# Prologue of the fused block: FFN weight preparation split into a vector stage and a transpose stage, and interleaved with batch 0's projections and first score maxima

A Trainium2 kernel in Tile, reviewed for correctness before it was run.

## The reference

~~~python
import numpy as np
import jax
import jax.numpy as jnp
def _softmax(x, axis=-1):
    return jax.nn.softmax(x, axis=axis)
def _gelu(x):
    return jax.nn.gelu(x, approximate=True)
def _silu(x):
    return jax.nn.silu(x)
def _sigmoid(x):
    return jax.nn.sigmoid(x)
def _layernorm(x, axis=-1, eps=1e-05):
    m = jnp.mean(x, axis=axis, keepdims=True)
    v = jnp.var(x, axis=axis, keepdims=True)
    return (x - m) / jnp.sqrt(v + eps)
def _scatter_add(tgt, idx, src, axis=0):
    return tgt.at[idx].add(src)
def _segment_sum(src, seg, n):
    return jax.ops.segment_sum(src, seg, n)
kernel_name = 'mk_seq_preln_d1_jaxref_r2_746ca2'
def setup_inputs(seed: int=0):
    np.random.seed(seed)
    _w = jnp.asarray
    def _L0_attn_setup():
        import jax, jax.numpy as jnp
        import numpy as np
        B, S, E, H = (2, 1024, 512, 16)
        HD = E // H
        LAMBDA_INIT = 0.8
        EPS = 1e-06
        key = jax.random.key(seed)
        ks = jax.random.split(key, 8)
        return {'x': jax.random.normal(ks[0], (B, S, E), dtype=jnp.float32), 'w_qkv': jax.random.normal(ks[1], (E, 3 * E), dtype=jnp.float32) * E ** (-0.5), 'wo': jax.random.normal(ks[2], (E, E), dtype=jnp.float32) * E ** (-0.5), 'lambda_q1': jax.random.normal(ks[3], (HD,), dtype=jnp.float32) * 0.1, 'lambda_q2': jax.random.normal(ks[4], (HD,), dtype=jnp.float32) * 0.1, 'lambda_k1': jax.random.normal(ks[5], (HD,), dtype=jnp.float32) * 0.1, 'lambda_k2': jax.random.normal(ks[6], (HD,), dtype=jnp.float32) * 0.1, 'norm_w': jnp.ones((H, HD), dtype=jnp.float32)}
    _L0_attn_in = _L0_attn_setup()
    def _L0_ffn_setup():
        import jax, jax.numpy as jnp
        import numpy as np
        def _bitlinear(x, w_latent):
            scale = jax.lax.stop_gradient(jnp.clip(jnp.mean(jnp.abs(w_latent), axis=1, keepdims=True), 1e-05, None))
            tern = jnp.clip(jnp.round(w_latent / scale), -1.0, 1.0)
            w = w_latent + jax.lax.stop_gradient(tern - w_latent)
            return x @ (w * scale).T
        key = jax.random.key(seed)
        ks = jax.random.split(key, 6)
        dim, hidden, rank = (512, 2048, 16)
        B, S = (4, 2048)
        x = jax.random.normal(ks[0], (B, S, dim), dtype=jnp.float32)
        w_fc = 0.02 * jax.random.normal(ks[1], (hidden, dim), dtype=jnp.float32)
        w_proj = 0.02 * jax.random.normal(ks[2], (dim, hidden), dtype=jnp.float32)
        u = 0.02 * jax.random.normal(ks[3], (hidden, rank), dtype=jnp.float32)
        v = 0.02 * jax.random.normal(ks[4], (rank, dim), dtype=jnp.float32)
        fast_b = jax.random.normal(ks[5], (rank, rank), dtype=jnp.float32)
        gate = jnp.float32(0.05)
        return {'x': x, 'fast_b': fast_b, 'w_fc': w_fc, 'w_proj': w_proj, 'u': u, 'v': v, 'gate': gate}
    _L0_ffn_in = _L0_ffn_setup()
    _d = {'L0_attn_x': _L0_attn_in['x'], 'L0_attn_w_qkv': _L0_attn_in['w_qkv'], 'L0_attn_wo': _L0_attn_in['wo'], 'L0_attn_lambda_q1': _L0_attn_in['lambda_q1'], 'L0_attn_lambda_q2': _L0_attn_in['lambda_q2'], 'L0_attn_lambda_k1': _L0_attn_in['lambda_k1'], 'L0_attn_lambda_k2': _L0_attn_in['lambda_k2'], 'L0_attn_norm_w': _L0_attn_in['norm_w'], 'L0_ffn_fast_b': _L0_ffn_in['fast_b'], 'L0_ffn_w_fc': _L0_ffn_in['w_fc'], 'L0_ffn_w_proj': _L0_ffn_in['w_proj'], 'L0_ffn_u': _L0_ffn_in['u'], 'L0_ffn_v': _L0_ffn_in['v'], 'L0_ffn_gate': _L0_ffn_in['gate']}
    _x0 = _d['L0_attn_x']
    _d['L0_attn_x'] = jax.random.normal(jax.random.fold_in(jax.random.key(seed), 1), (8, 1024, 512), dtype=_x0.dtype)
    del _x0
    return _d
def reference(L0_attn_x, L0_attn_w_qkv, L0_attn_wo, L0_attn_lambda_q1, L0_attn_lambda_q2, L0_attn_lambda_k1, L0_attn_lambda_k2, L0_attn_norm_w, L0_ffn_fast_b, L0_ffn_w_fc, L0_ffn_w_proj, L0_ffn_u, L0_ffn_v, L0_ffn_gate):
    def _L0_attn_ref(x, w_qkv, wo, lambda_q1, lambda_q2, lambda_k1, lambda_k2, norm_w):
        import jax, jax.numpy as jnp
        import numpy as np
        B, S, E, H = (2, 1024, 512, 16)
        HD = E // H
        LAMBDA_INIT = 0.8
        EPS = 1e-06
        b, s, e = x.shape
        qkv = x @ w_qkv
        q, k, v = jnp.split(qkv, 3, axis=-1)
        def to_heads(t):
            return t.reshape(b, s, H, HD).transpose(0, 2, 1, 3)
        q, k, v = (to_heads(q), to_heads(k), to_heads(v))
        q1, q2 = jnp.split(q, 2, axis=-1)
        k1, k2 = jnp.split(k, 2, axis=-1)
        scale = 1.0 / jnp.sqrt(jnp.asarray(HD, dtype=x.dtype))
        a1 = jax.nn.softmax(jnp.einsum('bhsd,bhtd->bhst', q1, k1) * scale, axis=-1)
        a2 = jax.nn.softmax(jnp.einsum('bhsd,bhtd->bhst', q2, k2) * scale, axis=-1)
        lam = jnp.exp(jnp.dot(lambda_q1, lambda_k1)) - jnp.exp(jnp.dot(lambda_q2, lambda_k2)) + LAMBDA_INIT
        a = a1 - lam * a2
        out = jnp.einsum('bhst,bhtd->bhsd', a, v)
        rms = jnp.sqrt(jnp.mean(out * out, axis=-1, keepdims=True) + EPS)
        out_n = out / rms * norm_w[None, :, None, :] * (1.0 - LAMBDA_INIT)
        out_cat = out_n.reshape(b, H * s, HD)
        out_final = out_cat.transpose(0, 2, 1).reshape(b, s, e)
        return out_final @ wo
    def _L0_ffn_ref(x, fast_b, w_fc, w_proj, u, v, gate):
        import jax, jax.numpy as jnp
        import numpy as np
        def _bitlinear(x, w_latent):
            scale = jax.lax.stop_gradient(jnp.clip(jnp.mean(jnp.abs(w_latent), axis=1, keepdims=True), 1e-05, None))
            tern = jnp.clip(jnp.round(w_latent / scale), -1.0, 1.0)
            w = w_latent + jax.lax.stop_gradient(tern - w_latent)
            return x @ (w * scale).T
        h = _bitlinear(x, w_fc) + gate * (x @ v.T @ fast_b.T @ u.T)
        r = jnp.maximum(h, 0.0)
        return _bitlinear(r * r, w_proj)
    x = L0_attn_x
    x = x + _L0_attn_ref(_layernorm(x, axis=-1), L0_attn_w_qkv, L0_attn_wo, L0_attn_lambda_q1, L0_attn_lambda_q2, L0_attn_lambda_k1, L0_attn_lambda_k2, L0_attn_norm_w)
    x = x + _L0_ffn_ref(_layernorm(x, axis=-1), L0_ffn_fast_b, L0_ffn_w_fc, L0_ffn_w_proj, L0_ffn_u, L0_ffn_v, L0_ffn_gate)
    return x
_drawn_inputs = setup_inputs
def setup_inputs(seed=0):
    import zlib
    import numpy as np
    out = dict(_drawn_inputs(seed))
    spreads = {'L0_attn_norm_w': (1.0, 0.2)}
    factors = {'L0_attn_lambda_q1': 2.892,
     'L0_attn_lambda_k1': 5.667,
     'L0_attn_lambda_k2': 3.179,
     'L0_ffn_fast_b': 8.0,
     'L0_ffn_u': 8.0,
     'L0_ffn_v': 8.0}
    for name, (base, spread) in spreads.items():
        noise = np.random.default_rng([zlib.crc32(name.encode()), seed]).standard_normal(out[name].shape)
        drawn = base * np.exp(spread * noise) if base else spread * noise
        out[name] = jnp.asarray(drawn.astype(out[name].dtype))
    for name, factor in factors.items():
        out[name] = (out[name] * factor).astype(out[name].dtype)
    return out
~~~

## The kernel before

This version passed the check below.

~~~python
from contextlib import ExitStack
import concourse.bass as bass
import concourse.tile as tile
from concourse import mybir
from concourse.masks import make_identity
from concourse._compat import with_exitstack
F32 = mybir.dt.float32
F32R = mybir.dt.float32r
AF = mybir.ActivationFunctionType
ALU = mybir.AluOpType
AX = mybir.AxisListType
ET = mybir.EngineType
PSUM = bass.MemoryType.PSUM
DRAM = bass.MemoryType.DRAM
P = 128
LN_EPS = 1e-5
RMS_EPS = 1e-6
LAMBDA_INIT = 0.8
@with_exitstack
def attention_phase(
    ctx, tc, consts, x, w_qkv, wo, lq1, lq2, lk1, lk2, norm_w, x1_dram, dpool, big, prep,
):
    nc = tc.nc
    B, S, E = x.shape
    H, HD = norm_w.shape
    KC = E // P
    NS = S // P
    NHP = H // 2
    HS = S // 2
    SCALE = float(HD) ** -0.5
    NU = B * H * 2
    ident, neg_half = consts
    wpool = ctx.enter_context(tc.tile_pool(name="a_w", bufs=1))
    wqk = big.tile([P, KC, 2 * E], F32, tag="wqk", name="wqk")
    wv = wpool.tile([P, KC, E], F32, name="wv")
    wo_sb = wpool.tile([P, KC, E], F32, name="wo_sb")
    nw = wpool.tile([P, NHP], F32, name="nw")
    one_nlam = wpool.tile([P, 1], F32, name="one_nlam")
    ones = wpool.tile([P, HD], F32, name="ones")
    nc.gpsimd.memset(ones, 1.0)
    one2 = wpool.tile([P, P], F32R, name="one2")
    nms = [wpool.tile([P, HS], F32R, name=f"nms{i}") for i in range(3)]
    for t in (one2, *nms):
        nc.gpsimd.memset(t.bitcast(F32), 0.0)
    for sm in range(2):
        nc.gpsimd.memset(one2[64 * sm : 64 * sm + 2, :].bitcast(F32), 1.0)
    p_x = ctx.enter_context(tc.tile_pool(name="a_x", bufs=4))
    p_pc = ctx.enter_context(tc.tile_pool(name="a_pc", bufs=2))
    p_tk = ctx.enter_context(tc.tile_pool(name="a_tk", bufs=3))
    p_tq = ctx.enter_context(tc.tile_pool(name="a_tq", bufs=5))
    p_s = ctx.enter_context(tc.tile_pool(name="a_s", bufs=4))
    ps_mx = ctx.enter_context(tc.tile_pool(name="a_ps_mx", bufs=3, space=PSUM))
    ps_1 = ctx.enter_context(tc.tile_pool(name="a_ps_1", bufs=4, space=PSUM))
    ps_acc = ctx.enter_context(tc.tile_pool(name="a_ps_acc", bufs=1, space=PSUM))
    wsrc = w_qkv.rearrange("(kc p) n -> p kc n", p=P)
    def constants(stage):
        lam_in = stage.tile([P, 4, HD], F32, name="lam_in")
        for i, src in enumerate((lq1, lq2, lk1, lk2)):
            nc.sync.dma_start(lam_in[:, i, :], src.partition_broadcast(P))
        lam_pr = stage.tile([P, 2, HD], F32, name="lam_pr")
        nc.vector.tensor_mul(lam_pr, lam_in[:, 0:2, :], lam_in[:, 2:4, :])
        lam_s = stage.tile([P, 2], F32, name="lam_s")
        nc.vector.tensor_reduce(lam_s, lam_pr, AX.X, ALU.add)
        lam_e = stage.tile([P, 2], F32, name="lam_e")
        nc.scalar.activation(lam_e, lam_s, AF.Exp)
        nc.vector.tensor_sub(one_nlam, lam_e[:, 1:2], lam_e[:, 0:1])
        nc.vector.tensor_scalar_add(one_nlam, one_nlam, -LAMBDA_INIT)
        nc.vector.memset(one_nlam[0:64, :], 1.0)
        nw_in = stage.tile([P, NHP], F32, name="nw_in")
        for i in range(4):
            nc.sync.dma_start(
                nw_in[HD * i : HD * i + HD, :],
                norm_w.rearrange("(a h) d -> h d a", h=2)[i // 2],
            )
        nc.vector.tensor_scalar_mul(nw, nw_in, 1.0 - LAMBDA_INIT)
    hT_of, v_of, qk_of, og_of = {}, {}, {}, {}
    def one_bank():
        return ps_1.tile([P, 512], F32, tag="one", name="one")
    def begin_batch(b):
        hT_of[b] = big.tile([P, KC, S], F32, tag="hT", name="hT")
        v_of[b] = big.tile([P, NS, E], F32, tag="v", name="v", bufs=2)
        qk_of[b] = dpool.tile([2, E, 4, S], F32, tag="qk", name="qk", bufs=2)
    def norm_stats(b, t):
        xs = p_x.tile([P, E], F32, tag="x", name="xs")
        nc.sync.dma_start(xs, x[b, t * P : (t + 1) * P])
        bs = p_s.tile([P, 6], F32, tag="bs", name="bs")
        mv = p_s.tile([P, 2], F32, tag="mv", name="mv")
        nc.vector.bn_stats(bs, xs)
        nc.vector.bn_aggr(mv, bs)
        rs = p_s.tile([P, 1], F32, tag="rs", name="rs")
        nc.gpsimd.tensor_scalar(rs, mv[:, 1:2], LN_EPS, 1.0, ALU.add, ALU.mult)
        nc.gpsimd.tensor_tensor(rs, rs, neg_half[:, 0:1], ALU.pow)
        nb = p_s.tile([P, 1], F32, tag="nb", name="nb")
        nc.gpsimd.tensor_scalar(nb, mv[:, 0:1], rs, -1.0, ALU.mult, ALU.mult)
        return xs, nb, rs
    def norm_apply(xs, nb, rs):
        nc.scalar.activation(xs, xs, AF.Identity, bias=nb, scale=rs)
        return xs
    def turn_tile(b, t, xs):
        tr = one_bank()
        for kc in range(KC):
            nc.tensor.transpose(tr[:, kc * P : (kc + 1) * P], xs[:, kc * P : (kc + 1) * P], ident)
        return lambda: nc.scalar.copy(
            hT_of[b][:, :, t * P : (t + 1) * P], tr.rearrange("p (k t) -> p k t", k=KC)
        )
    def value_tile(b, c):
        pv = one_bank()
        for kc in range(KC):
            nc.tensor.matmul(
                pv, hT_of[b][:, kc, c * P : (c + 1) * P], wv[:, kc, :],
                start=(kc == 0), stop=(kc == KC - 1),
            )
        return lambda: nc.scalar.copy(v_of[b][:, c, :], pv)
    def project(b, which, blk, half):
        ps = one_bank()
        c0 = which * E + blk * P
        tok = slice(half * HS, half * HS + HS)
        for kc in range(KC):
            nc.tensor.matmul(
                ps, wqk[:, kc, c0 : c0 + P], hT_of[b][:, kc, tok],
                start=(kc == 0), stop=(kc == KC - 1),
            )
        def post():
            by = SCALE if which == 0 else 1.0
            pc = p_pc.tile([P, 2, HS], F32R, tag="pc", name="pc")
            nc.scalar.activation(pc[:, 0, :], ps, AF.Copy, scale=by)
            nc.vector.scalar_tensor_tensor(
                pc[:, 1, :], ps, by, pc[:, 0, :].bitcast(F32), ALU.mult, ALU.subtract
            )
            dst = qk_of[b][which, blk * P : (blk + 1) * P, :, tok]
            for i in range(2):
                four = dst[:, i::2, :] if which == 0 else dst[:, 2 * i : 2 * i + 2, :]
                nc.sync.dma_start(four, pc.bitcast(F32))
        return post
    tk_of, tq_of = {}, {}
    def stack(b, which, h):
        return qk_of[b][which, h * HD : (h + 1) * HD].rearrange("r i t -> (r i) t")
    def load_keys(g):
        tk_of[g] = p_tk.tile([P, S], F32R, tag="tk", name="tk")
        nc.sync.dma_start(tk_of[g].bitcast(F32), stack(g // H, 1, g % H))
    def load_queries(u):
        b, h = divmod(u // 2, H)
        cols = slice((u % 2) * HS, (u % 2) * HS + HS)
        tq_of[u] = p_tq.tile([P, HS], F32R, tag="tq", name="tq")
        nc.sync.dma_start(tq_of[u].bitcast(F32), stack(b, 0, h)[:, cols])
    nm_of, nm2_of = {}, {}
    def max_scores(u, i):
        c, kh = divmod(i, 2)
        if i == 0:
            nm_of[u] = p_s.tile([P, 2, 2, 4], F32, tag="nm", name="nm", bufs=2)
        mx = [ps_mx.tile([P, 512], F32, tag="mx", name="mx") for _ in range(2)]
        for sm in range(2):
            rows = slice(64 * sm, 64 * sm + 64)
            nc.tensor.matmul(
                mx[sm], tq_of[u][rows, c * P : (c + 1) * P],
                tk_of[u // 2][rows, kh * 512 : kh * 512 + 512], start=True, stop=True,
            )
        def post():
            for sm in range(2):
                nc.vector.tensor_reduce(
                    nm_of[u][:, kh, sm, c : c + 1], mx[sm], AX.X, ALU.max, negate=True
                )
            if i == 7:
                nm = nm_of.pop(u)
                nm2_of[u] = p_s.tile([P, 8], F32, tag="nm2", name="nm2", bufs=2)
                nc.vector.tensor_reduce(
                    nm2_of[u], nm.rearrange("p k s c -> p (s c) k"), AX.X, ALU.min
                )
        return post
    def max_turn(u):
        tr = one_bank()
        nc.tensor.transpose(tr[0:8, 0:P], nm2_of.pop(u), ident)
        def post():
            mt = p_s.tile([8, 2, P], F32R, tag="mt", name="mt", bufs=2)
            nc.vector.tensor_copy(mt[:, 0, :], tr[0:8, 0:P])
            nc.vector.tensor_sub(mt[:, 1, :], tr[0:8, 0:P], mt[:, 0, :].bitcast(F32))
            md = dpool.tile([2, 4, 2, P], F32, tag="md", name="md", bufs=4)
            nc.sync.dma_start(md.rearrange("s c a t -> (s c) a t"), mt.bitcast(F32))
            for sm in range(2):
                nc.sync.dma_start(
                    nms[u % 3][64 * sm : 64 * sm + 2].bitcast(F32)
                    .rearrange("a (c t) -> a c t", c=4),
                    md[sm].rearrange("c a t -> a c t"),
                )
        return post
    e_of, es_of, acc_of, avs_of = {}, {}, {}, {}
    def exp_scores(u, kc):
        if kc % 2 == 0:
            e_of[u, kc // 2] = p_e.tile([P, 2, 2, HS], F32, tag="e", name="e")
        e = e_of[u, kc // 2]
        st = [one_bank() for _ in range(2)]
        for w, m, cols in (
            (one2, nms[u % 3], slice(0, P)),
            (tk_of[u // 2], tq_of[u], slice(kc * P, (kc + 1) * P)),
        ):
            for sm in range(2):
                rows = slice(64 * sm, 64 * sm + 64)
                nc.tensor.matmul(
                    st[sm], w[rows, cols], m[rows, :], start=(w is one2), stop=(w is not one2)
                )
        for sm in range(2):
            nc.scalar.activation(e[:, kc % 2, sm, :], st[sm], AF.Exp)
    def light(u):
        return u >= NU - 2 * H
    def add_up(u, kc):
        e = e_of[u, kc // 2]
        if kc == 2:
            es_of[u] = p_es.tile([P, 2, 2, HS], F32, tag="es", name="es")
            nc.gpsimd.tensor_add(es_of[u], e_of[u, 0], e)
        elif kc == 4 or kc == 6 and not light(u):
            nc.gpsimd.tensor_add(es_of[u], es_of[u], e)
    def quarters(out, w, e, start, stop):
        for g in range(4):
            nc.tensor.matmul(
                out[32 * g : 32 * g + 32, :], w,
                e[:, g // 2, (g % 2) * (HS // 2) : (g % 2 + 1) * (HS // 2)],
                start=start, stop=stop,
            )
    def values(u, kc):
        b, h = divmod(u // 2, H)
        if kc == 0:
            acc_of[u] = ps_acc.tile([P, HS // 2], F32, tag="acc", name="acc")
        quarters(
            acc_of[u], v_of[b][:, kc, h * HD : (h + 1) * HD], e_of[u, kc // 2][:, kc % 2],
            kc == 0, kc == NS - 1,
        )
    def evict(u):
        avs_of[u] = p_s.tile([P, 2, HS // 2], F32, tag="avs", name="avs", bufs=3)
        nc.scalar.activation(avs_of[u][:, 0, :], acc_of.pop(u), AF.Copy, scale=one_nlam)
    def sums(u):
        ps = one_bank()
        es = es_of.pop(u)
        parts = [t[:, i] for t in ((es, e_of[u, 3]) if light(u) else (es,)) for i in range(2)]
        for i, part in enumerate(parts):
            quarters(ps[:, 0 : HS // 2], ones, part, i == 0, i == len(parts) - 1)
        return lambda: nc.scalar.copy(avs_of[u][:, 1, :], ps[:, 0 : HS // 2])
    def heads_out(u):
        avs = avs_of.pop(u)
        to = one_bank()
        for i in range(2):
            for c in range(2):
                nc.tensor.transpose(
                    to[:, (2 * i + c) * P : (2 * i + c + 1) * P],
                    avs[:, i, c * P : (c + 1) * P], ident,
                )
        def post():
            parts = to.rearrange("p (i c s a d) -> p i s c a d", i=2, c=2, s=2, a=2)
            rc = p_s.tile([P, 2, 2, 2], F32, tag="rc", name="rc")
            for sm in range(2):
                nc.vector.reciprocal(rc[:, sm], parts[:, 1, sm, :, :, 0])
            o12 = p_s.tile([P, 2, 2, 2, HD], F32, tag="o12", name="o12", bufs=2)
            for sm in range(2):
                nc.vector.tensor_mul(
                    o12[:, sm], parts[:, 0, sm],
                    rc[:, sm].rearrange("p c (a o) -> p c a o", o=1)
                    .to_broadcast([P, 2, 2, HD]),
                )
            n = u // 4
            if u % 4 == 0:
                og_of[n] = p_o.tile([P, 4, P], F32, tag="og", name="og")
            col = (u % 4) * HD
            og = og_of[n][:, :, col : col + HD]
            nc.gpsimd.tensor_add(
                og.rearrange("p (a c) d -> p c a d", a=2), o12[:, 0], o12[:, 1]
            )
        return post
    sq_of, ss_of = {}, {}
    def rms_squares(n):
        sq_of[n] = p_y.tile([P, 4, P], F32, tag="sq", name="sq")
        nc.scalar.activation(sq_of[n], og_of[n], AF.Square)
    def rms_sums(n):
        ss_of[n] = p_s.tile([P, 16], F32, tag="ss", name="ss")
        nc.vector.tensor_reduce(
            ss_of[n], sq_of.pop(n).rearrange("p c (g d) -> p (c g) d", d=HD), AX.X, ALU.add
        )
    def rms_apply(n):
        og, ss = og_of[n], ss_of.pop(n)
        nc.gpsimd.tensor_scalar(ss, ss, 1.0 / HD, RMS_EPS, ALU.mult, ALU.add)
        nc.gpsimd.tensor_tensor(ss, ss, neg_half[:, 0:16], ALU.pow)
        og_g = og.rearrange("p c (g d) -> p (c g) d", d=HD)
        nc.gpsimd.tensor_mul(
            og_g, og_g, ss.rearrange("p (g o) -> p g o", o=1).to_broadcast([P, 16, HD])
        )
    def output_rows(n):
        b, hp = divmod(n, NHP)
        xr = p_y.tile([P, E], F32, tag="xr", name="xr")
        rows = x[b].rearrange("(d r) e -> r d e", d=HD)
        for r in range(4):
            nc.sync.dma_start(xr[32 * r : 32 * r + 32, :], rows[4 * hp + r])
        py = one_bank()
        for c in range(KC):
            nc.tensor.matmul(
                py, og_of[n][:, c, :], wo_sb[:, c, :],
                start=(c == 0), stop=(c == KC - 1),
            )
        def post():
            y = p_y.tile([P, E], F32, tag="y", name="y")
            nc.vector.scalar_tensor_tensor(y, py, nw[:, hp : hp + 1], xr, ALU.mult, ALU.add)
            nc.sync.dma_start(x1_dram[n], y)
        return post
    def prepare(b):
        stats, tiles = {}, {}
        def start():
            begin_batch(b)
            stats[0] = norm_stats(b, 0)
        def advance(t):
            post = turn_tile(b, t, tiles.pop(t)) if t >= 0 else None
            if 0 <= t + 2 < NS:
                tiles[t + 2] = norm_apply(*stats.pop(t + 2))
            if t + 3 < NS:
                stats[t + 3] = norm_stats(b, t + 3)
            return post
        steps = [start] + [lambda t=t: advance(t) for t in range(-2, NS)]
        for blk in range(E // P):
            for which in range(2):
                for half in range(2):
                    steps.append(lambda w=which, k=blk, f=half: project(b, w, k, f))
            steps += [lambda c=c: value_tile(b, c) for c in (2 * blk, 2 * blk + 1)]
        return steps
    AHEAD = 16
    def whole(step):
        post = step()
        if post:
            post()
    engines = {ET.PE, ET.Activation, ET.DVE, ET.Pool}
    with tc.tile_pool(name="a_stage", bufs=1) as stage, tc.manual_schedule(engines=engines):
        begin_batch(0)
        stats = [norm_stats(0, t) for t in range(4)]
        nc.sync.dma_start(wqk, wsrc[:, :, : 2 * E])
        for t in range(NS):
            turn_tile(0, t, norm_apply(*stats[t]))()
            if t + 4 < NS:
                stats.append(norm_stats(0, t + 4))
        nc.gpsimd.dma_start(wv, wsrc[:, :, 2 * E :])
        nc.gpsimd.dma_start(wo_sb, wo.rearrange("(kc p) n -> p kc n", p=P))
        constants(stage)
        others = prep.steps(stage, lambda: ps_mx.tile([P, 512], F32, tag="mx", name="tr"))
        steps = prepare(0)[NS + 3 :]
        heads = len(steps) - AHEAD
        for i, step in enumerate(steps):
            whole(step)
            while len(others) * len(steps) > prep.count * (len(steps) - 1 - i):
                others.pop(0)()
            if i == heads - 1:
                load_keys(0)
                load_queries(0)
            if i >= heads and (i - heads) % 2 == 1:
                um, im = divmod(i - heads - 1, NS)
                if im == 0:
                    if um % 2 == 1:
                        load_keys(um // 2 + 1)
                    load_queries(um + 1)
                max_scores(um, im)()
                max_scores(um, im + 1)()
                if im == 0 and um > 0:
                    whole(lambda: max_turn(um - 1))
    p_e = ctx.enter_context(tc.tile_pool(name="a_e", bufs=5))
    p_es = ctx.enter_context(tc.tile_pool(name="a_es", bufs=2))
    p_o = ctx.enter_context(tc.tile_pool(name="a_o", bufs=3))
    p_y = ctx.enter_context(tc.tile_pool(name="a_y", bufs=1))
    fill, later = [], {}
    done = None
    with tc.manual_schedule(engines=engines):
        for s in range(0, NS * NU + 2, 2):
            u, kc = divmod(s, NS)
            um, im = divmod(s + AHEAD, NS)
            if done is not None:
                evict(done)
                done = None
            if u > NU - 2 * H and kc == 0:
                prep.fetch()
            if um < NU:
                if im == 0 and um + 1 < NU:
                    if um % 2 == 1:
                        load_keys(um // 2 + 1)
                    load_queries(um + 1)
                max_scores(um, im)()
            if u < NU:
                if u % (2 * H) == 0 and kc == 0:
                    assert not fill
                    fill = prepare(u // (2 * H) + 1) if u + 2 * H < NU else []
                exp_scores(u, kc)
                exp_scores(u, kc + 1)
                add_up(u, kc)
            reduce = max_scores(um, im + 1) if um < NU else None
            posts = []
            if fill and (kc == 0 or kc == 4 and u % (2 * H) >= H and u % 4 == 0):
                posts.append(fill.pop(0)())
            if kc == 0 and um <= NU:
                posts.append(max_turn(um - 1))
            if kc == 0 and 2 <= u <= NU + 1:
                posts.append(heads_out(u - 2))
                if u % 4 == 1:
                    n = u // 4 - 1
                    later[u, 6] = lambda n=n: rms_squares(n)
                    later[u + 1, 0] = lambda n=n: rms_sums(n)
                    later[u + 1, 2] = lambda n=n: rms_apply(n)
                    later[u + 2, 4] = lambda n=n: output_rows(n)
            if (u, kc) in later:
                posts.append(later.pop((u, kc))())
            if 1 <= u <= NU and kc == (2 if light(u - 1) else 6):
                posts.append(sums(u - 1))
            if reduce:
                reduce()
            if 2 <= s < NS * NU + 2:
                uv, kv = divmod(s - 2, NS)
                values(uv, kv)
                values(uv, kv + 1)
                if kv == NS - 2:
                    done = uv
            for post in posts:
                if post:
                    post()
        evict(done)
    prep.fetch_rest()
    n = NU // 4 - 1
    whole(lambda: sums(NU - 1))
    whole(lambda: heads_out(NU - 1))
    for step in (*later.values(), *(lambda f=f: f(n) for f in (rms_squares, rms_sums, rms_apply, output_rows))):
        whole(step)
class FfnWeights:
    def __init__(self, tc, ident, dpool, cpool, big, fast_b, w_fc, w_proj, u, v, gate):
        self.tc, self.nc, self.ident, self.big = tc, tc.nc, ident, big
        self.inputs = fast_b, w_fc, w_proj, u, v, gate
        self.HID, self.R = u.shape
        self.E = E = w_fc.shape[1]
        self.KC, self.NJ = E // P, self.HID // P
        self.s_fc = cpool.tile([P, self.NJ], F32, name="s_fc")
        self.s_pr = cpool.tile([P, E], F32, name="s_pr")
        self.wfc_d = dpool.tile([P, self.KC, self.HID], F32, name="wfc_d")
        self.wpr_d = dpool.tile([P, self.NJ, E], F32, name="wpr_d")
        self.us_d = dpool.tile([P, self.HID], F32, name="us_d")
        self.m1_d = dpool.tile([P, 2, self.KC, 4 * self.R], F32, name="m1_d")
        self.wfc, self.wpr = [], []
        self.fetches = None
    def ternary(self, pool, w, width, scale, tag):
        nc = self.nc
        sc = pool.tile([P, 2], F32, tag="sc", name="sc", bufs=4)
        t = pool.tile([P, width], F32, tag=f"t{tag}", name="t", bufs=2)
        nc.scalar.activation(t, w, AF.Abs, accum_out=scale)
        nc.vector.tensor_scalar(scale, scale, 1.0 / width, 1e-5, ALU.mult, ALU.max)
        nc.vector.tensor_scalar_mul(sc[:, 0:1], scale, 0.5)
        nc.vector.tensor_scalar_mul(sc[:, 1:2], scale, -0.5)
        nc.vector.tensor_scalar(t, w, sc[:, 1:2], None, ALU.is_lt)
        nc.vector.scalar_tensor_tensor(t, w, sc[:, 0:1], t, ALU.is_gt, ALU.subtract)
        return t
    def steps(self, pool, bank):
        nc, ident, KC, NJ, E, HID, R = (
            self.nc, self.ident, self.KC, self.NJ, self.E, self.HID, self.R
        )
        fast_b, w_fc, w_proj, u, v, gate = self.inputs
        state = {}
        def load_fc(j):
            w = pool.tile([P, E], F32, tag="wf", name="wf", bufs=3)
            nc.sync.dma_start(w, w_fc[j * P : (j + 1) * P, :])
            state["f", j] = w
        def fc(j):
            if j == 0:
                load_fc(0)
                load_fc(1)
            if j + 2 < NJ:
                load_fc(j + 2)
            t = self.ternary(pool, state.pop(("f", j)), E, self.s_fc[:, j : j + 1], "f")
            if j % 2 == 0:
                state["wt"] = pool.tile([P, KC, 2 * P], F32, tag="wt", name="wt", bufs=2)
            tr = bank()
            for kc in range(KC):
                nc.tensor.transpose(tr[:, kc * P : (kc + 1) * P], t[:, kc * P : (kc + 1) * P], ident)
            nc.scalar.copy(
                state["wt"][:, :, (j % 2) * P : (j % 2 + 1) * P],
                tr.rearrange("p (k h) -> p k h", k=KC),
            )
            if j % 2 == 1:
                nc.sync.dma_start(self.wfc_d[:, :, (j - 1) * P : (j + 1) * P], state["wt"])
        def load_pr(i):
            w = pool.tile([P, HID], F32, tag="wp", name="wp", bufs=1)
            nc.sync.dma_start(w, w_proj[i * P : (i + 1) * P, :])
            state["p", i] = w
        def proj_tern(i):
            if i == 0:
                load_pr(0)
            if i + 1 < KC:
                load_pr(i + 1)
            if i == 0:
                state["sc4"] = pool.tile([P, KC], F32, name="sc4")
            state["t"] = self.ternary(
                pool, state.pop(("p", i)), HID, state["sc4"][:, i : i + 1], "p"
            )
        def proj_turn(i, half):
            t = state["t"]
            wq = pool.tile([P, NJ // 2, P], F32, tag="wq", name="wq", bufs=2)
            for jj in range(2):
                tr = bank()
                for a in range(4):
                    j = 8 * half + 4 * jj + a
                    nc.tensor.transpose(
                        tr[:, a * P : (a + 1) * P], t[:, j * P : (j + 1) * P], ident
                    )
                nc.scalar.copy(
                    wq[:, 4 * jj : 4 * jj + 4, :], tr.rearrange("p (a h) -> p a h", a=4)
                )
            nc.sync.dma_start(
                self.wpr_d[:, 8 * half : 8 * half + 8, i * P : (i + 1) * P], wq
            )
            if half == 1:
                scb = pool.tile([P, P], F32, tag="scb", name="scb")
                nc.vector.tensor_copy(scb, state["sc4"][:, i : i + 1].to_broadcast([P, P]))
                pb = bank()
                nc.tensor.matmul(pb[:, 0:P], scb, ident, start=True, stop=True)
                nc.scalar.copy(self.s_pr[:, i * P : (i + 1) * P], pb[:, 0:P])
        def rows_u():
            g_sb = pool.tile([P, 1], F32, name="g_sb")
            nc.sync.dma_start(g_sb, gate.partition_broadcast(P))
            u_sb = pool.tile([P, NJ, R], F32, name="u_sb")
            nc.sync.dma_start(u_sb, u.rearrange("(j p) r -> p j r", p=P))
            rs_fc = pool.tile([P, NJ], F32, name="rs_fc")
            nc.vector.reciprocal(rs_fc, self.s_fc)
            nc.vector.tensor_scalar_mul(rs_fc, rs_fc, g_sb)
            nc.vector.tensor_mul(
                u_sb, u_sb, rs_fc.rearrange("p (j o) -> p j o", o=1).to_broadcast([P, NJ, R])
            )
            uh = pool.tile([P, NJ, R], F32R, name="uh")
            nc.vector.tensor_copy(uh, u_sb)
            ur = pool.tile([P, NJ, P], F32, tag="tp", name="ur", bufs=2)
            nc.gpsimd.memset(ur, 0.0)
            for i in range(2):
                nc.vector.tensor_copy(ur[:, :, 32 * i : 32 * i + R], uh.bitcast(F32))
                nc.vector.tensor_sub(ur[:, :, 32 * i + R : 32 * i + 2 * R], u_sb, uh.bitcast(F32))
            state["ur"] = ur
        def turn_u(jj):
            tr = bank()
            for a in range(4):
                nc.tensor.transpose(
                    tr[:, a * P : (a + 1) * P], state["ur"][:, 4 * jj + a, :], ident
                )
            us = pool.tile([P, 512], F32, tag="us", name="us", bufs=2)
            nc.scalar.copy(us, tr)
            nc.sync.dma_start(self.us_d[:, jj * 512 : (jj + 1) * 512], us)
        def low():
            fb_sb = pool.tile([R, R], F32, name="fb_sb")
            nc.sync.dma_start(fb_sb, fast_b)
            v_sb = pool.tile([R, E], F32, name="v_sb")
            nc.sync.dma_start(v_sb, v)
            fbT = pool.tile([R, R], F32, name="fbT")
            pf = bank()
            nc.tensor.matmul(pf[0:R, 0:R], fb_sb, ident[0:R, 0:R], start=True, stop=True)
            nc.vector.tensor_copy(fbT, pf[0:R, 0:R])
            pm = bank()
            for kc in range(KC):
                nc.tensor.matmul(
                    pm[:, kc * R : (kc + 1) * R], v_sb[:, kc * P : (kc + 1) * P], fbT,
                    start=True, stop=True,
                )
            m1 = pool.tile([P, KC, 4, R], F32, name="m1")
            for i in range(4):
                nc.vector.tensor_copy(
                    m1[:, :, i, :], pm[:, 0 : KC * R].rearrange("p (k r) -> p k r", k=KC)
                )
            m1f = m1.rearrange("p k a r -> p k (a r)")
            hl = pool.tile([P, 2, KC, 4 * R], F32R, name="hl")
            nc.vector.tensor_copy(hl[:, 0], m1f)
            nc.vector.tensor_sub(hl[:, 1], m1f, hl[:, 0].bitcast(F32))
            nc.sync.dma_start(self.m1_d, hl.bitcast(F32))
        todo = [lambda j=j: fc(j) for j in range(NJ)]
        for i in range(KC):
            todo.append(lambda i=i: proj_tern(i))
            todo += [lambda i=i, h=h: proj_turn(i, h) for h in range(2)]
        todo.append(rows_u)
        todo += [lambda jj=jj: turn_u(jj) for jj in range(NJ // 4)]
        todo.append(low)
        self.count = len(todo)
        return todo
    def half(self, kind, i):
        nc, KC, NJ, E, HID = self.nc, self.KC, self.NJ, self.E, self.HID
        loads = []
        if kind == "fc":
            t = self.big.tile([P, KC, HID // 2], F32R, tag=("wqk", "hT")[i], name="wfc")
            self.wfc.append(t)
            src = self.wfc_d[:, :, i * HID // 2 : (i + 1) * HID // 2]
            for kc in range(KC):
                loads.append(lambda kc=kc: nc.sync.dma_start(t[:, kc].bitcast(F32), src[:, kc]))
        else:
            t = self.big.tile([P, NJ // 2, E], F32R, tag="v", name="wpr", bufs=2)
            self.wpr.append(t)
            src = self.wpr_d[:, i * NJ // 2 : (i + 1) * NJ // 2]
            for a in range(4):
                two = slice(2 * a, 2 * a + 2)
                loads.append(
                    lambda two=two: nc.sync.dma_start(t[:, two].bitcast(F32), src[:, two])
                )
        return loads
    def fetch(self):
        if self.fetches is None:
            self.fetches = self.half("fc", 0) + self.half("fc", 1) + self.half("pr", 0)
        if self.fetches:
            self.fetches.pop(0)()
    def fetch_rest(self):
        for load in self.fetches + self.half("pr", 1):
            load()
@with_exitstack
def ffn_phase(ctx, tc, consts, x1_dram, weights, out):
    nc = tc.nc
    B, S, E = out.shape
    HID, R = weights.HID, weights.R
    KC = E // P
    NJ = HID // P
    ident, neg_half = consts
    s_fc, s_pr = weights.s_fc, weights.s_pr
    p_x = ctx.enter_context(tc.tile_pool(name="f_x", bufs=2))
    p_h = ctx.enter_context(tc.tile_pool(name="f_h", bufs=2))
    p_s = ctx.enter_context(tc.tile_pool(name="f_s", bufs=2))
    wpool = ctx.enter_context(tc.tile_pool(name="f_w", bufs=1))
    m1h = wpool.tile([P, KC, P], F32R, name="m1h")
    m1l = wpool.tile([P, KC, P], F32R, name="m1l")
    us = wpool.tile([P, HID], F32R, name="us")
    ts = [wpool.tile([P, 512], F32R, name=f"ts{i}") for i in range(2)]
    for t in (m1h, m1l, *ts):
        nc.gpsimd.memset(t.bitcast(F32), 0.0)
    for i, t in enumerate((m1h, m1l)):
        nc.sync.dma_start(t[:, :, 0 : 4 * R].bitcast(F32), weights.m1_d[:, i])
    nc.sync.dma_start(us.bitcast(F32), weights.us_d)
    ps_y = ctx.enter_context(tc.tile_pool(name="f_ps_y", bufs=4, space=PSUM))
    ps_f = ctx.enter_context(tc.tile_pool(name="f_ps_f", bufs=2, space=PSUM))
    ps_t = ctx.enter_context(tc.tile_pool(name="f_ps_t", bufs=2, space=PSUM))
    p_hT = ctx.enter_context(tc.tile_pool(name="f_hT", bufs=2))
    p_r = ctx.enter_context(tc.tile_pool(name="f_r", bufs=3))
    p_o = ctx.enter_context(tc.tile_pool(name="f_o", bufs=3))
    def split(hi, lo, src):
        nc.scalar.copy(hi, src)
        nc.vector.tensor_sub(lo, src, hi.bitcast(F32))
    NG = B * S // 512
    x_of, hT_of, ts_of = {}, {}, {}
    def norm(g):
        xs = p_x.tile([P, 4, E], F32, tag="x", name="xs")
        nc.sync.dma_start(xs, x1_dram[4 * g : 4 * g + 4].rearrange("n p e -> p n e"))
        hTh = p_hT.tile([P, KC, 512], F32R, tag="hTh", name="hTh")
        hTl = p_hT.tile([P, KC, 512], F32R, tag="hTl", name="hTl")
        mv = p_s.tile([P, 4, 2], F32, tag="mv", name="mv")
        for i in range(4):
            bs = p_s.tile([P, 6], F32, tag="bs", name="bs")
            nc.vector.bn_stats(bs, xs[:, i, :])
            nc.vector.bn_aggr(mv[:, i, :], bs)
        rs = p_s.tile([P, 4], F32, tag="rs", name="rs")
        nc.gpsimd.tensor_scalar(rs, mv[:, :, 1], LN_EPS, 1.0, ALU.add, ALU.mult)
        nc.gpsimd.tensor_tensor(rs, rs, neg_half[:, 0:4], ALU.pow)
        for i in range(4):
            h = p_h.tile([P, E], F32, tag="h", name="h")
            nc.vector.tensor_scalar(
                h, xs[:, i, :], mv[:, i, 0:1], rs[:, i : i + 1], ALU.subtract, ALU.mult
            )
            tr = ps_t.tile([P, KC, P], F32, tag="tr", name="tr")
            for kc in range(KC):
                nc.tensor.transpose(tr[:, kc, :], h[:, kc * P : (kc + 1) * P], ident)
            cols = slice(i * P, (i + 1) * P)
            split(hTh[:, :, cols], hTl[:, :, cols], tr)
        x_of[g], hT_of[g] = xs, (hTh, hTl)
    def low_rank(g):
        pt = ps_t.tile([P, 512], F32, tag="tr", name="pt")
        n = 0
        for kc in range(KC):
            for m in (m1h, m1l):
                for hT in hT_of[g]:
                    nc.tensor.matmul(
                        pt, m[:, kc, :], hT[:, kc, :], start=(n == 0), stop=(n == 4 * KC - 1)
                    )
                    n += 1
        t = ts[g % 2]
        nc.scalar.copy(t[0:32, :], pt[0:32, :])
        th = p_r.tile([64, 512], F32R, tag="th", name="th")
        nc.scalar.copy(th[32:64, :], pt[32:64, :])
        nc.vector.tensor_sub(t[32:64, :], pt[32:64, :], th[32:64, :].bitcast(F32))
        ts_of[g] = t
    def hidden(g, j):
        pf = ps_f.tile([P, 512], F32, tag="f", name="pf")
        cols = slice(j * P, (j + 1) * P)
        half, jh = divmod(j, NJ // 2)
        w = weights.wfc[half][:, :, jh * P : (jh + 1) * P]
        for kc in range(KC):
            for i, hT in enumerate(hT_of[g]):
                nc.tensor.matmul(
                    pf, w[:, kc, :], hT[:, kc, :], start=(kc == 0 and i == 0), stop=False
                )
        nc.tensor.matmul(pf, us[:, cols], ts_of[g], start=False, stop=True)
        r = p_r.tile([P, 512], F32, tag="r", name="r")
        nc.scalar.activation(r, pf, AF.Relu, scale=s_fc[:, j : j + 1])
        r2 = p_r.tile([P, 512], F32, tag="r2", name="r2")
        nc.gpsimd.tensor_mul(r2, r, r)
        r2h = p_r.tile([P, 512], F32R, tag="r2h", name="r2h")
        r2l = p_r.tile([P, 512], F32R, tag="r2l", name="r2l")
        nc.vector.tensor_copy(r2h, r2)
        nc.vector.tensor_sub(r2l, r2, r2h.bitcast(F32))
        return r2h, r2l
    def contract(ys, j, r2s):
        for i in range(4):
            for k, r2 in enumerate(r2s):
                nc.tensor.matmul(
                    ys[i], r2[:, i * P : (i + 1) * P],
                    weights.wpr[j // (NJ // 2)][:, j % (NJ // 2), :],
                    start=(j == 0 and k == 0), stop=(j == NJ - 1 and k == 1),
                )
    norm(0)
    low_rank(0)
    for g in range(NG):
        ys = [ps_y.tile([P, E], F32, tag="y", name="y") for _ in range(4)]
        pending = []
        for j in range(NJ):
            pending.append((j, hidden(g, j)))
            if len(pending) > 2:
                contract(ys, *pending.pop(0))
            if j == NJ // 2 and g + 1 < NG:
                norm(g + 1)
        if g + 1 < NG:
            low_rank(g + 1)
        for p in pending:
            contract(ys, *p)
        xs = x_of.pop(g)
        for i in range(4):
            b, hp = divmod(4 * g + i, 8)
            o = p_o.tile([P, E], F32, tag="o", name="o")
            nc.vector.tensor_mul(o, ys[i], s_pr)
            nc.gpsimd.tensor_add(o, o, xs[:, i, :])
            rows = out[b].rearrange("(d r) e -> r d e", d=32)
            for r in range(4):
                nc.gpsimd.dma_start(rows[4 * hp + r], o[32 * r : 32 * r + 32, :])
@with_exitstack
def block_kernel(
    ctx: ExitStack, tc: tile.TileContext, x, w_qkv, wo, lq1, lq2, lk1, lk2, norm_w,
    fast_b, w_fc, w_proj, u, v, gate, out,
):
    nc = tc.nc
    B, S, E = x.shape
    cpool = ctx.enter_context(tc.tile_pool(name="consts", bufs=1))
    dpool = ctx.enter_context(tc.tile_pool(name="scratch", bufs=1, space=DRAM))
    ident = cpool.tile([P, P], F32, name="ident")
    make_identity(nc, ident)
    neg_half = cpool.tile([P, 32], F32, name="neg_half")
    nc.gpsimd.memset(neg_half, -0.5)
    consts = (ident, neg_half)
    x1_dram = dpool.tile([B * S // P, P, E], F32, name="x1_dram")
    big = ctx.enter_context(tc.tile_pool(name="big", bufs=1))
    weights = FfnWeights(
        tc, ident, dpool, cpool, big, fast_b, w_fc, w_proj, u, v, gate
    )
    attention_phase(
        tc, consts, x, w_qkv, wo, lq1, lq2, lk1, lk2, norm_w, x1_dram, dpool, big, weights
    )
    ffn_phase(tc, consts, x1_dram, weights, out)
_INS = [
    "L0_attn_x", "L0_attn_w_qkv", "L0_attn_wo", "L0_attn_lambda_q1", "L0_attn_lambda_q2",
    "L0_attn_lambda_k1", "L0_attn_lambda_k2", "L0_attn_norm_w", "L0_ffn_fast_b",
    "L0_ffn_w_fc", "L0_ffn_w_proj", "L0_ffn_u", "L0_ffn_v", "L0_ffn_gate",
]
def kernel(**inputs):
    import numpy as np
    import concourse.bacc as bacc
    from concourse.bass_utils import run_bass_kernel_spmd
    nc = bacc.Bacc("TRN2", target_bir_lowering=False, num_devices=1)
    arrays, args = {}, []
    for name in _INS:
        a = np.ascontiguousarray(inputs[name])
        arrays[f"in_{name}"] = a
        args.append(
            nc.dram_tensor(f"in_{name}", a.shape, mybir.dt.from_np(a.dtype), kind="ExternalInput").ap()
        )
    out = nc.dram_tensor("out_0", arrays["in_L0_attn_x"].shape, F32, kind="ExternalOutput").ap()
    with tile.TileContext(nc) as tc:
        block_kernel(tc, *args, out)
    r = run_bass_kernel_spmd(nc, [arrays], core_ids=[0])
    return r.results[0]["out_0"]
~~~

## The change

The prologue should keep TensorE busy while the FFN weights are made ternary and transposed. Each preparation item becomes a pair: a front half of elementwise work, issued ahead of a projection step, and a back half of transposes, issued one step later, so that TensorE does not wait for the ternary arithmetic. Two pairs run per step for the first eight steps and one per step afterwards, next to one `max_scores` call per step. The `tf` and `wf` buffers grow to four so that items from two steps can be live at once.

~~~diff
--- before.py
+++ after.py
@@ -336,25 +336,32 @@
         constants(stage)
         others = prep.steps(stage, lambda: ps_mx.tile([P, 512], F32, tag="mx", name="tr"))
         steps = prepare(0)[NS + 3 :]
         heads = len(steps) - AHEAD
+        turns = []
         for i, step in enumerate(steps):
-            whole(step)
-            while len(others) * len(steps) > prep.count * (len(steps) - 1 - i):
-                others.pop(0)()
-            if i == heads - 1:
-                load_keys(0)
-                load_queries(0)
-            if i >= heads and (i - heads) % 2 == 1:
-                um, im = divmod(i - heads - 1, NS)
+            now = [others.pop(0) for _ in range(2 if i < heads else 1) if others]
+            for before, _ in now:
+                if before:
+                    before()
+            posts = [step()]
+            for turn in turns:
+                turn()
+            turns = [turn for _, turn in now]
+            if i >= heads:
+                um, im = divmod(i - heads, NS)
                 if im == 0:
-                    if um % 2 == 1:
+                    if um == 0:
+                        load_keys(0)
+                        load_queries(0)
+                    else:
                         load_keys(um // 2 + 1)
+                        posts.append(max_turn(um - 1))
                     load_queries(um + 1)
-                max_scores(um, im)()
-                max_scores(um, im + 1)()
-                if im == 0 and um > 0:
-                    whole(lambda: max_turn(um - 1))
+                posts.append(max_scores(um, im))
+            for post in posts:
+                post()
+        assert not others and not turns
     p_e = ctx.enter_context(tc.tile_pool(name="a_e", bufs=5))
     p_es = ctx.enter_context(tc.tile_pool(name="a_es", bufs=2))
     p_o = ctx.enter_context(tc.tile_pool(name="a_o", bufs=3))
     p_y = ctx.enter_context(tc.tile_pool(name="a_y", bufs=1))
@@ -435,9 +442,9 @@
         self.fetches = None
     def ternary(self, pool, w, width, scale, tag):
         nc = self.nc
         sc = pool.tile([P, 2], F32, tag="sc", name="sc", bufs=4)
-        t = pool.tile([P, width], F32, tag=f"t{tag}", name="t", bufs=2)
+        t = pool.tile([P, width], F32, tag=f"t{tag}", name="t", bufs=4 if tag == "f" else 2)
         nc.scalar.activation(t, w, AF.Abs, accum_out=scale)
         nc.vector.tensor_scalar(scale, scale, 1.0 / width, 1e-5, ALU.mult, ALU.max)
         nc.vector.tensor_scalar_mul(sc[:, 0:1], scale, 0.5)
         nc.vector.tensor_scalar_mul(sc[:, 1:2], scale, -0.5)
@@ -450,18 +457,22 @@
         )
         fast_b, w_fc, w_proj, u, v, gate = self.inputs
         state = {}
         def load_fc(j):
-            w = pool.tile([P, E], F32, tag="wf", name="wf", bufs=3)
+            w = pool.tile([P, E], F32, tag="wf", name="wf", bufs=4)
             nc.sync.dma_start(w, w_fc[j * P : (j + 1) * P, :])
             state["f", j] = w
-        def fc(j):
+        def fc_tern(j):
             if j == 0:
-                load_fc(0)
-                load_fc(1)
-            if j + 2 < NJ:
-                load_fc(j + 2)
-            t = self.ternary(pool, state.pop(("f", j)), E, self.s_fc[:, j : j + 1], "f")
+                for k in range(3):
+                    load_fc(k)
+            state["ft", j] = self.ternary(
+                pool, state.pop(("f", j)), E, self.s_fc[:, j : j + 1], "f"
+            )
+            if j + 3 < NJ:
+                load_fc(j + 3)
+        def fc_turn(j):
+            t = state.pop(("ft", j))
             if j % 2 == 0:
                 state["wt"] = pool.tile([P, KC, 2 * P], F32, tag="wt", name="wt", bufs=2)
             tr = bank()
             for kc in range(KC):
@@ -535,17 +546,20 @@
                 )
             us = pool.tile([P, 512], F32, tag="us", name="us", bufs=2)
             nc.scalar.copy(us, tr)
             nc.sync.dma_start(self.us_d[:, jj * 512 : (jj + 1) * 512], us)
-        def low():
+        def low_in():
             fb_sb = pool.tile([R, R], F32, name="fb_sb")
             nc.sync.dma_start(fb_sb, fast_b)
             v_sb = pool.tile([R, E], F32, name="v_sb")
             nc.sync.dma_start(v_sb, v)
             fbT = pool.tile([R, R], F32, name="fbT")
             pf = bank()
             nc.tensor.matmul(pf[0:R, 0:R], fb_sb, ident[0:R, 0:R], start=True, stop=True)
             nc.vector.tensor_copy(fbT, pf[0:R, 0:R])
+            state["low"] = fbT, v_sb
+        def low_out():
+            fbT, v_sb = state.pop("low")
             pm = bank()
             for kc in range(KC):
                 nc.tensor.matmul(
                     pm[:, kc * R : (kc + 1) * R], v_sb[:, kc * P : (kc + 1) * P], fbT,
@@ -560,17 +574,15 @@
             hl = pool.tile([P, 2, KC, 4 * R], F32R, name="hl")
             nc.vector.tensor_copy(hl[:, 0], m1f)
             nc.vector.tensor_sub(hl[:, 1], m1f, hl[:, 0].bitcast(F32))
             nc.sync.dma_start(self.m1_d, hl.bitcast(F32))
-        todo = [lambda j=j: fc(j) for j in range(NJ)]
+        todo = [(lambda j=j: fc_tern(j), lambda j=j: fc_turn(j)) for j in range(NJ)]
         for i in range(KC):
-            todo.append(lambda i=i: proj_tern(i))
-            todo += [lambda i=i, h=h: proj_turn(i, h) for h in range(2)]
-        todo.append(rows_u)
-        todo += [lambda jj=jj: turn_u(jj) for jj in range(NJ // 4)]
-        todo.append(low)
-        self.count = len(todo)
-        return todo
+            todo.append((lambda i=i: proj_tern(i), lambda i=i: proj_turn(i, 0)))
+            todo.append((None, lambda i=i: proj_turn(i, 1)))
+        todo.append((rows_u, lambda: turn_u(0)))
+        todo += [(None, lambda jj=jj: turn_u(jj)) for jj in range(1, NJ // 4)]
+        return todo + [(None, low_in), (None, low_out)]
     def half(self, kind, i):
         nc, KC, NJ, E, HID = self.nc, self.KC, self.NJ, self.E, self.HID
         loads = []
         if kind == "fc":
~~~

## The check

The check is the build for the chip, then a run in the instruction-level simulator with its race detector on. The run must end, and the outputs must be finite and agree with the reference within bounds. The ways it can end:

A. it passes
B. a data race: two accesses to the same memory (SBUF, PSUM or DRAM) that nothing orders, a PSUM bank conflict among them
C. a semaphore race: a wait that different increments can meet, or an increment or clear that is not ordered with a wait and can change what the wait sees
D. deadlock or hang: instructions wait on each other for ever, whether the build finds the cycle, the simulator stops, or the run times out
E. NaN or inf turns up in an output or on the way
F. wrong values: finite, but they differ from the reference by more than the check allows
G. a read of memory that was never written or still holds another tile's data, or an access out of bounds
H. the build refuses the kernel: no space, an operand or instruction that the hardware rules do not allow, or a check of the builder such as low-precision accumulation
I. the chip stops the program with an error

## The review, before the run

**Schedule counts.** `prepare(0)[NS + 3 :]` leaves 24 steps and `heads` is 8. `steps()` now returns 16 + 8 + 1 + 3 + 2 = 30 pairs. Steps 0..7 take two each, and steps 8..21 take one each. The last back half runs at step 22, so `assert not others and not turns` holds.

**Score maxima.** Steps 8..23 give `(um, im)` = (0,0)..(1,7), the same 16 calls as before. `max_turn(0)` at step 16 follows the step 15 post that fills `nm2_of[0]`. `max_turn(1)` stays in the main loop. The first key and query loads at step 8 come after all four block 0 projections (steps 0..3).

**PSUM slots under the manual order.** Each back half opens a `mx` bank and copies it out before opening another. `max_scores` then opens two of three, which its post closes in the same step. `one_bank` holds at most two of four, the step's own and `max_turn`'s. No allocation waits for a release written later.

**`tf` and `wf`.** At step i, `fc_tern(2i)` and `fc_tern(2i+1)` run while tiles 2i-2 and 2i-1 await `fc_turn`, so four tiles are live in four slots. They are keyed by `state["ft", j]`, so each turn finds its own tile. `load_fc(j + 3)` reuses a slot whose reader came earlier.

**SBUF space.** The pools outside the stage sum to about 141,760 bytes per partition, and the stage pool is now about 70,368. The total is 212,128 against about 208 KiB, which the Trainium skill's "SBUF — State Buffer" page gives as usable. It is tight but fits; the main phase already needs about 211,392.

**The projection weights: least trust.** `proj_tern` and `proj_turn` are unchanged and share one unkeyed entry: `state["t"] = self.ternary(...)`, later `t = state["t"]`. Formerly `proj_tern(i)`, `proj_turn(i, 0)` and `proj_turn(i, 1)` ran consecutively. Now back halves lag one step, and the loop runs all `before()` calls ahead of `turn()`:

- Step 8: `proj_tern(0)` sets `state["t"]` to block 0's tile.
- Step 9: no front half; `proj_turn(0, 0)` reads block 0. Correct.
- Step 10: `proj_tern(1)` overwrites `state["t"]`; then `proj_turn(0, 1)` reads block 1's tile.

The same happens for `proj_turn(1, 1)` at step 12 and `proj_turn(2, 1)` at step 14. `proj_turn(3, 1)` at step 16 is right, because `rows_u` does not touch `state["t"]`.

So `wpr_d[:, 8:16, i*P:(i+1)*P]` for i = 0, 1, 2 holds the ternary signs of output rows i+1. That is 24 of the 64 weight blocks. The scales stay right, since `sc4` is indexed by column i. Output columns 0..383 get the wrong half-sum over hidden units 1024..2047.

**Does anything else object first?** The substituted tile is fully written, still owns its slot, and is ordered by Tile against the transposes. Block i's tile simply loses its second reader. Nothing is unwritten, stale or racing. `ur` shares tag `tp` and reuses block 2's slot only after its last reader.

**Size of the error.** With `fast_b`, `u` and `v` scaled by 8, the gated low-rank term gives h a spread of about 4. The FFN output has a spread of about 10, larger than the residual. Replacing half of a column's sum by an independent row's half gives an error of the same order, far outside any reasonable bound.

**Remaining items.** `low_in` passes `fbT, v_sb` to `low_out` through `state["low"]` one step later with no overwrite. `state["ur"]` and `state["wt"]` have single writers ahead of their readers. No change to the arithmetic can make NaN.

Chances: A 2, B 1, C 0.5, D 2, E 0.5, F 89, G 1, H 3.5, I 0.5.

Forecast: F

## The result

The version gave wrong values.

~~~text
output 0 (8, 1024, 512): relative error 8.566e-01 (under 2e-2 is asked for); farthest at (4, 503, 84): -68.13333129882812 for 142.72361755371094
~~~

## The repair

A later version passed the same check. Against the failing version:

~~~diff
--- before.py
+++ after.py
@@ -80,8 +80,9 @@
         hT_of[b] = big.tile([P, KC, S], F32, tag="hT", name="hT")
         v_of[b] = big.tile([P, NS, E], F32, tag="v", name="v", bufs=2)
         qk_of[b] = dpool.tile([2, E, 4, S], F32, tag="qk", name="qk", bufs=2)
-    def norm_stats(b, t):
-        xs = p_x.tile([P, E], F32, tag="x", name="xs")
+    def norm_stats(b, t, xs=None):
+        if xs is None:
+            xs = p_x.tile([P, E], F32, tag="x", name="xs")
         nc.sync.dma_start(xs, x[b, t * P : (t + 1) * P])
         bs = p_s.tile([P, 6], F32, tag="bs", name="bs")
         mv = p_s.tile([P, 2], F32, tag="mv", name="mv")
@@ -325,12 +326,21 @@
     engines = {ET.PE, ET.Activation, ET.DVE, ET.Pool}
     with tc.tile_pool(name="a_stage", bufs=1) as stage, tc.manual_schedule(engines=engines):
         begin_batch(0)
-        stats = [norm_stats(0, t) for t in range(4)]
-        nc.sync.dma_start(wqk, wsrc[:, :, : 2 * E])
+        xs4 = stage.tile([P, 4, E], F32, tag="tp", name="xs4", bufs=2)
+        stats = [norm_stats(0, t, xs4[:, t - 4, :] if t >= 4 else None) for t in range(NS)]
+        for blk in range(KC):
+            for which in range(2):
+                cols = slice(which * E + blk * P, which * E + blk * P + P)
+                nc.sync.dma_start(wqk[:, :, cols], wsrc[:, :, cols])
+        last = None
+        for xs, nb, rs in stats:
+            nc.vector.tensor_scalar(xs, xs, rs, nb, ALU.mult, ALU.add)
         for t in range(NS):
-            turn_tile(0, t, norm_apply(*stats[t]))()
-            if t + 4 < NS:
-                stats.append(norm_stats(0, t + 4))
+            post = turn_tile(0, t, stats[t][0])
+            if last:
+                last()
+            last = post
+        last()
         nc.gpsimd.dma_start(wv, wsrc[:, :, 2 * E :])
         nc.gpsimd.dma_start(wo_sb, wo.rearrange("(kc p) n -> p kc n", p=P))
         constants(stage)
@@ -494,11 +504,11 @@
                 load_pr(i + 1)
             if i == 0:
                 state["sc4"] = pool.tile([P, KC], F32, name="sc4")
-            state["t"] = self.ternary(
+            state["t", i] = self.ternary(
                 pool, state.pop(("p", i)), HID, state["sc4"][:, i : i + 1], "p"
             )
         def proj_turn(i, half):
-            t = state["t"]
+            t = state["t", i]
             wq = pool.tile([P, NJ // 2, P], F32, tag="wq", name="wq", bufs=2)
             for jj in range(2):
                 tr = bank()
~~~

## Which parts matter

Each of these was run through the same check:

- only the part of the repair at lines 83 to 84 (from `def norm_stats(b, t):`) of the failing version: gave wrong values, as before
- the repair without its part at lines 328 to 333 (from `stats = [norm_stats(0, t) for t in range(4)]`) of the failing version: passed the check

## Why

The fault is one Python dictionary entry that holds a tile between two calls, with the next writer of that entry now running in between. `proj_tern` stores its result with `state["t"] = self.ternary(`, and `proj_turn` fetches it with `t = state["t"]`. Neither line is in the change. What changed is the order in which the calls are made.

In the old list, `proj_tern(i)`, `proj_turn(i, 0)` and `proj_turn(i, 1)` were consecutive entries, so one unkeyed entry was enough. The new list pairs `proj_tern(i)` with `proj_turn(i, 0)`, followed by a pair `(None, lambda i=i: proj_turn(i, 1))`. The loop runs the front halves of a step, then the projection step, then the back halves saved from the step before (`for turn in turns:`).

Steps 0 to 7 use up the 16 `fc` pairs. From step 8 on, one pair is taken per step:

- Step 8: `proj_tern(0)` stores tile 0.
- Step 9: there is no front half; `proj_turn(0, 0)` reads tile 0.
- Step 10: `proj_tern(1)` stores tile 1 over it; then `proj_turn(0, 1)` reads tile 1.
- Steps 12 and 14 repeat this for `proj_turn(1, 1)` and `proj_turn(2, 1)`.
- Step 16: `rows_u` leaves the entry alone, so `proj_turn(3, 1)` reads the right tile.

The second half of `wpr_d` (hidden units 1024 to 2047) therefore holds the ternary signs of the next block's rows for output columns 0 to 383. That is 24 of the 64 weight blocks. The scales in `sc4` are indexed by `i` and stay right. The tile read by mistake is written, live and ordered against its readers, so only the values suffer.

The size fits. If 3/8 of the FFN output's variance is replaced by an independent sum of the same variance, the relative error is about sqrt(2 × 3/8) = 0.866, and the residual in the denominator lowers it slightly. The tool reports `8.566e-01`. This assumes a root-mean-square kind of measure, whose definition is not shown. The farthest point, `(4, 503, 84)`, lies in column 84, inside the affected columns.

The repair keys the entry: `state["t", i] = self.ternary(` and `t = state["t", i]`. Each back half then finds its own block. Tag `tp` has two slots; tile i and tile i+1 are both live when `proj_turn(i, 1)` runs, and tile i+2 is first written two steps later, after that read. This cures the fault: the weights themselves become right.

The rest of the repair has nothing to do with it. The optional `xs` argument of `norm_stats`, applied alone, "gave wrong values, as before". The repair without the rewritten layer-norm prologue and the split `wqk` load "passed the check". What remains in that passing version is the keyed entry and the `norm_stats` argument, which does nothing while every call leaves it at its default. The keyed lines entirely alone were not run, but these two runs and the code leave no other candidate.

The evidence shows only one output point, not a map of the error by column, so the restriction to columns 0 to 383 rests on the code.

## On a chip

A chip would be given the same wrong transposes, because the wrong tile is chosen in Python while the kernel is built and its address goes into the transposes. This rests on the code; nothing shown was run on a chip.

## The review in hindsight

The review was right, and it named the faulty lines before the run. The deciding step was to leave the diff and look at functions it did not touch: "`proj_tern` and `proj_turn` are unchanged and share one unkeyed entry". It then traced steps 8, 9 and 10, with each step's front halves ahead of the older back halves, and stated the outcome for steps 12, 14 and 16.

The review had also noted that `state["ft", j]`, which the change added, is keyed; beside it the missing key stands out. The review also asked whether another check would object first, and closed that: the substituted tile is written, live and ordered. Its list of wrong columns includes the reported column 84, and its estimate that the error is of the same order as the output fits `8.566e-01`.

## What to carry to other kernels

When a change splits one step into a producer and a later consumer, list every Python variable or dictionary entry that carries a tile between them, including in functions the diff leaves untouched. A consumer finds its own tile in an unkeyed entry only if no later producer has stored there in between; count out the new order and see whether the next producer comes before the last consumer. Swapping one live, fully written tile for another drew no complaint from build or race detector here; only the comparison with the reference showed it.
